# A change to a kernel

A Trainium2 kernel in raw Bass. Each change is traced through the code before it is run; then its result is given, and at the end why.

## The inputs

From the reference program:

~~~python
kernel_name = 'mk_prb_d1_jaxref_r8_51bd08'
~~~

The reference program's inputs, by name, type and shape:

~~~text
L0_attn_x: float32 [16, 256, 128]
L0_attn_W_q: float32 [128, 128]
L0_attn_W_k: float32 [128, 128]
L0_attn_W_v: float32 [128, 128]
L0_attn_W_o: float32 [128, 128]
L0_attn_gn_weight: float32 [128]
L0_attn_gn_bias: float32 [128]
L0_ffn_norm_w: float32 [128]
L0_ffn_w_macro: float32 [4, 128]
L0_ffn_w_micro: float32 [4, 2, 128]
L0_ffn_w1: float32 [8, 256, 128]
L0_ffn_w2: float32 [8, 128, 256]
~~~

## The kernel

This version passes the check below. Parts that the changes do not touch are left out, as marked.

~~~python
from contextlib import ExitStack
import concourse.bass as bass
from concourse import mybir
F32 = mybir.dt.float32
F32R = mybir.dt.float32r
ALU = mybir.AluOpType
ACT = mybir.ActivationFunctionType
AX_X = mybir.AxisListType.X
P = 128
B, T, D = 16, 256, 128
H = 16
DH = D // H
GH = 4
G = H // GH
TB = T // P
ITEM = 512
TI = ITEM // P
NI = B * T // ITEM
SLOTS = 2 * NI
E = 8
NG, PG = 4, 2
F = 256
FC = F // P
K = E * FC
LAG = 3
RING = 4
NR = NG + E
# ... lines 28 to 43 stand in the diff
GN_OPS = 10
def constants():
    import numpy as np
    c = np.zeros((P, NCONST), np.float32)
    def put(name, a):
        lo, hi = CONST[name]
        c[:, lo:hi] = np.asarray(a, np.float64).reshape(a.shape[0], -1)
# ... lines 51 to 60 left out
    put("kdecay", g ** -t)
    q = g ** t / np.sqrt(DH)
    mask = ((head % GH)[:, None, None] == np.arange(GH)[None, :, None]).astype(float)
    put("qdecay", mask * q[:, None, :])
# ... lines 65 to 71 stand in the diff
def wait(eng, sem, value):
    if isinstance(value, int) and value <= 0:
        return
    eng.wait_ge(sem, value)
def program(nc, x, w_q, w_k, w_v, w_o, gn_weight, gn_bias, norm_w, w_macro, w_micro, w1, w2, const, out):
    z_dram = nc.dram_tensor("z_rounds", (2 * NI * ITEM, D), F32, kind="Internal").ap()
    xa_dram = nc.dram_tensor("x_plus_attn", (B * T, D), F32, kind="Internal").ap()
    c_dram = nc.dram_tensor("combine", (SLOTS * E * TI, P), F32, kind="Internal").ap()
    x_rows = x.rearrange("b t d -> (b t) d")
    out_rows = out.rearrange("b t d -> (b t) d")
    def item_rows(rows, i):
        return rows[bass.ds(i * ITEM, ITEM), :].rearrange("(t p) d -> p t d", p=P)
    def batch_rows(rows, b):
        return rows[bass.ds(b * T, T), :].rearrange("(t p) d -> p t d", p=P)
    with ExitStack() as ctx:
        def sb(name, shape, dt=F32):
            return ctx.enter_context(nc.sbuf_tensor(name, shape, dt))
        def bank(name):
            return ctx.enter_context(nc.psum_tensor(name, [P, 512], F32))
        def sem(name):
            return ctx.enter_context(nc.semaphore(name))
        cst = sb("cst", [P, NCONST])
        def const_of(name):
            return cst[:, CONST[name][0]:CONST[name][1]]
        ident = const_of("ident")
        vecs = sb("vecs", [P, 3])
        norm_col, gnw_col, gnb_col = (vecs[:, n:n + 1] for n in range(3))
# ... lines 99 to 106 stand in the diff
        w2lo = sb("w2lo", [P, K, P], F32R)
        xall = sb("xall", [P, LNC, LNT, D])
        w1nat = sb("w1nat", [P, K, D])
        w2nat_sb = sb("w2nat", [P, E, F])
        w2nat = w2nat_sb[:]
        def w2nat_block(c):
            return w2nat_sb[:, c // FC, (c % FC) * P:(c % FC + 1) * P]
        stats = sb("stats", [P, LNC, LNT, 6])
        ln = sb("ln", [P, LNC, 6, LNT])
        zt = sb("zt", [P, TI, D])
        zn = sb("zn", [P, TI, D])
        ms = sb("ms", [P, 2, TI])
# ... lines 119 to 124 stand in the diff
        combine = sb("combine_tok", [P, NG, PG, TI])
        combine_T = sb("combine_T", [E * TI, P])
        cbc = sb("cbc", [P, 2, E, ITEM])
        hf = sb("hf", [P, RING, ITEM])
# ... lines 129 to 135 left out
        xt = sb("xt", [P, TB, D])
        xres = sb("xres", [P, TB, D])
# ... lines 138 to 141 left out
        vpad = sb("vpad", [P, TB, G, GH, GH, DH])
# ... lines 143 to 146 left out
        gst = sb("gst", [P, 6])
        gsq = sb("gsq", [P, 3])
        gmv = sb("gmv", [P, 2])
        ghm = sb("ghm", [P, 2])
        gv = sb("gv", [P, 4])
        ynT = sb("ynT", [P, T])
        xa_out = sb("xa_out", [P, TB, D])
# ... lines 154 to 159 stand in the diff
        s_rnat = sem("s_rnat")
        s_w1nat = sem("s_w1nat")
        s_w2nat = sem("s_w2nat")
        s_xall = [sem(f"s_xall{n}") for n in range(LNC)]
        s_zt = sem("s_zt")
        s_xt = sem("s_xt")
        s_xres = sem("s_xres")
# ... lines 167 to 169 left out
        s_z_stored = sem("s_z_stored")
        s_xa_stored = sem("s_xa_stored")
        s_c_stored = sem("s_c_stored")
        s_wtp = sem("s_wtp")
# ... lines 174 to 180 stand in the diff
        s_ms = sem("s_ms")
        s_rstd = sem("s_rstd")
        s_zn = sem("s_zn")
# ... lines 184 to 189 stand in the diff
        s_tanh = sem("s_tanh")
        s_cT = sem("s_cT")
        s_cT_sb = sem("s_cT_sb")
# ... lines 193 to 199 left out
        s_fin = sem("s_fin")
# ... lines 201 to 212 left out
        s_A = sem("s_A")
        s_av = sem("s_av")
        s_gn = sem("s_gn")
        s_gn_ps = sem("s_gn_ps")
        s_gn_mean = sem("s_gn_mean")
        s_gn_ms = sem("s_gn_ms")
        s_gn_pow = sem("s_gn_pow")
        s_yn = sem("s_yn")
        s_wo = sem("s_wo")
        s_wo_sb = sem("s_wo_sb")
        s_zero = sem("s_zero")
        def slots_of(eng, slot, pairs_alone=0):
# ... lines 225 to 233 left out
            slot(SLOTS - 1, 1, second=True, last=True)
        block = ctx.enter_context(nc.Block())
        @block.sync
        def _(sp):
# ... lines 238 to 258 stand in the diff
                rows = c_dram[bass.ds(j * (E * TI), E * TI), :]
                sp.dma_start(rows, combine_T[:]).then_inc(s_c_stored, 16)
                wait(sp, s_prod, prods)
                sp.wait_ge(s_c_stored, at(j, 16, 16))
# ... lines 263 to 269 stand in the diff
                    sp.wait_ge(s_xa_stored, (i - NI) * 32 + 32)
                    sp.dma_start(xa_in[:], item_rows(xa_dram, i - NI)).then_inc(s_xa_in, 16)
            def finish_store(i, second):
                if second:
                    sp.wait_ge(s_fin_out, at(i - NI, 1, 1))
                else:
# ... lines 276 to 298 stand in the diff
            sp.wait_ge(s_xa_stored, 16 * B)
# ... lines 300 to 324 stand in the diff
                wait(pe, s_cT_sb, at(j, 1, 0))
                for t in range(TI):
                    mm = pe.transpose(pp[:, t * P:(t + 1) * P], zn[:, t, :], ident)
# ... lines 328 to 339 stand in the diff
                pe.transpose(pp[0:E * TI, 0:P], combine[:].rearrange("p g k t -> p (g k t)"), ident)\
                    .then_inc(s_cT, 1)
            def expert_up(i, par, k):
                if k == 0:
                    pe.wait_ge(s_zlo, at(i, 1, 1))
                wait(pe, s_hhi, at(i, K, k - 1))
# ... lines 346 to 348 left out
                pe.matmul(o, w1hi[:, k, :], zlo[:, par, :], start=False, stop=True).then_inc(s_up, 1)
            def expert_down(i, k):
                e, first = k // FC, k % FC == 0
                pe.wait_ge(s_hlo, at(i, K, k + 1))
                if first:
                    wait(pe, s_prod, at(i, E, e - 1))
                o = down[e % 2][:, :]
                pe.matmul(o, w2hi[:, k, :], hhi[:, k % RING, :], start=first, stop=False)
                pe.matmul(o, w2lo[:, k, :], hhi[:, k % RING, :], start=False, stop=False)
                pe.matmul(o, w2hi[:, k, :], hlo[:, k % RING, :], start=False, stop=not first)\
                    .then_inc(s_down, 1)
            def finish(i, par):
                pe.wait_ge(s_acc, at(i, E - 1, E - 1))
                pe.wait_ge(s_logit_sb, at(i, 1, 1) if isinstance(i, int) and i == SLOTS - 1 else at(i, 1, 2))
                for t in range(TI):
# ... lines 364 to 377 stand in the diff
                for t in range(TB):
                    mm = pe.matmul(m0[:, t * T:(t + 1) * T], xT[:, t * P:(t + 1) * P],
                                   wT[:, 1:3, :].rearrange("p a n -> p (a n)"), start=True, stop=True)
                mm.then_inc(s_vk, 1)
            def ret_state(i):
                pe.wait_ge(s_k0, at(i, 1, 1))
                pe.wait_ge(s_v_sb, at(i, V_COPIES, V_COPIES))
                pe.wait_ge(s_qk_sb, at(i, QK_OPS, QK_OPS))
                pe.matmul(m1[:, 0:P], k0[:], v0[:], start=True, stop=True).then_inc(s_state, 1)
            def ret_score(i, t, g):
                o = (m0, m1)[g % 2]
                if t == 0 and g == 1:
                    pe.wait_ge(s_state_sb, at(i, 1, 1))
                n = t * G + g
                if n >= 2:
                    pe.wait_ge(s_A, at(i, TB * G, n - 1))
                rows = slice(32 * g, 32 * g + 32)
                pe.matmul(o[:, :], kT[rows, t * P:(t + 1) * P], qblk[rows, :, t * P:(t + 1) * P],
                          start=True, stop=True, tile_position=(32 * g, 0)).then_inc(s_score, 1)
            def ret_av(i, t):
# ... lines 398 to 404 stand in the diff
                    for g in range(G):
                        mm = pe.matmul(yy[32 * g:32 * g + 32, t * P:(t + 1) * P],
                                       vpad[:, t, g, h, :, :].rearrange("p a b -> p (a b)"),
                                       A[:, t, g, h, :], start=(t == 0 and h == 0), stop=(h == GH - 1),
                                       tile_position=(0, 32 * g), skip_group_check=True)
# ... lines 410 to 426 stand in the diff
                    if k >= LAG:
                        expert_down(i, k - LAG)
                    elif not first:
                        expert_down(i - 1, k - LAG + K)
                    if k == 0:
                        ret_transpose(i)
                    if k == 1:
                        ret_qk(i)
# ... lines 435 to 466 stand in the diff
            act.dma_start(rnat[0:NG, :], w_macro).then_inc(s_rnat, 16)
            act.dma_start(rnat[NG:NR, :], w_micro.rearrange("g e d -> (g e) d")).then_inc(s_rnat, 16)
            act.dma_start(vecs[:, 0:1], norm_w.rearrange("(p o) -> p o", o=1)).then_inc(s_vecs, 16)
            act.dma_start(vecs[:, 1:2], gn_weight.rearrange("(p o) -> p o", o=1)).then_inc(s_vecs, 16)
# ... lines 471 to 492 stand in the diff
                act.activation(rt[:, 7, :], rt[:, 3, :], ACT.Abs).then_inc(s_tanh, 1)
                act.wait_ge(s_tanh, at(j, 3, 2))
                act.activation(rt[:, 8, :], rt[:, 7, :], ACT.Tanh, scale=0.5).then_inc(s_tanh, 1)
            def prep_combine(j):
                act.wait_ge(s_cT, at(j, 1, 1))
                wait(act, s_c_stored, at(j, 16, 0))
                act.activation(combine_T[:], pp[0:E * TI, 0:P], ACT.Copy).then_inc(s_cT_sb, 1)
            def hidden(i, k):
                act.wait_ge(s_up, at(i, K, k + 1))
                wait(act, s_hlo, at(i, K, k + 1 - RING))
                act.activation(hf[:, k % RING, :], up[k % 2][:, :], ACT.Silu).then_inc(s_hf, 1)
                wait(act, s_down, at(i, K, k + 1 - RING))
                act.activation(hhi[:, k % RING, :], up[k % 2][:, :], ACT.Silu).then_inc(s_hhi, 1)
            def ret_xT(i):
                act.wait_ge(s_xT, at(i, 1, 1))
                wait(act, s_vk, at(i, 1, 0))
                act.activation(xT[:], m0[:, 0:T], ACT.Copy).then_inc(s_xT_sb, 1)
            def ret_v(i):
                act.wait_ge(s_vk, at(i, 1, 1))
                wait(act, s_av, at(i, TB, 0))
                for t in range(TB):
                    src = m0[:, t * T + P:(t + 1) * T].rearrange("p (g h d) -> p g h d", g=G, h=GH)
                    flat = vpad[:, t].rearrange("p g h a d -> p g (h a) d")[:, :, ::GH + 1, :]
                    act.activation(flat, src, ACT.Copy).then_inc(s_v_sb, 1)
                act.activation(v0[:], m0[:, P:T], ACT.Copy).then_inc(s_v_sb, 1)
            def ret_norm(i):
                act.wait_ge(s_gn, at(i, GN_OPS, GN_OPS))
# ... lines 520 to 529 stand in the diff
                    if k == 0:
# ... lines 531 to 589 stand in the diff
                dve.wait_ge(s_ms, at(j, 2, 1))
                dve.tensor_scalar(ms[:, 1, :], ms[:, 0, :], 1.0 / D, RMS_EPS, ALU.mult, ALU.add)\
                    .then_inc(s_ms, 1)
            def prep_low(j, par):
                dve.wait_ge(s_zhi, at(j, 1, 1))
                dve.scalar_tensor_tensor(out=zlo[:, par, :], in0=pp[:, :], scalar=norm_col,
                                         in1=zhi[:, par, :].bitcast(F32), op0=ALU.mult, op1=ALU.subtract)\
# ... lines 597 to 603 stand in the diff
                return rt[:, n, 0:TI]
            def wide(ap):
                return ap.unsqueeze(2).broadcast_to([P, TI, NG])
            def router(j, part):
                m = logit[:, :, 0:NG]
                u = logit[:, :, NG:NR].rearrange("p t (g k) -> p t g k", k=PG)
                def need(n):
                    dve.wait_ge(s_router, at(j, ROUTER_OPS, n))
                if part == 0:
                    dve.wait_ge(s_logit_sb, at(j, 1, 1))
# ... lines 614 to 690 left out
            def finish(i, second):
                dve.wait_ge(s_fin, at(i, 1, 1))
                dve.wait_ge(s_base, at(i, 16, 16))
                dve.wait_ge(s_z_stored, (i + LNC) * 16)
                flat = res[:].rearrange("p t d -> p (t d)")
                dve.tensor_tensor(flat, pp[:, :], base[:].rearrange("p t d -> p (t d)"), ALU.add)\
                    .then_inc(s_fin_sum, 1)
                if second:
                    dve.wait_ge(s_fin_sum, at(i, 1, 1))
                    dve.wait_ge(s_xa_in, at(i - NI, 16, 16))
                    dve.tensor_tensor(flat, flat, xa_in[:].rearrange("p t d -> p (t d)"), ALU.add)\
                        .then_inc(s_fin_out, 1)
# ... lines 703 to 708 left out
                dve.tensor_tensor(q1[:], m1[:, P:T], const_of("qdecay_plain"), ALU.mult).then_inc(s_qk_sb, 1)
                dve.tensor_tensor(kT[:], m1[:, T:2 * T], const_of("kdecay"), ALU.mult).then_inc(s_qk_sb, 1)
            def ret_k0(i):
                dve.wait_ge(s_v_sb, at(i, V_COPIES, V_COPIES))
                dve.tensor_tensor(k0[:], m0[:, 0:P], const_of("kdecay_tok"), ALU.mult).then_inc(s_k0, 1)
            def ret_state(i):
                dve.wait_ge(s_state, at(i, 1, 1))
                dve.tensor_tensor(state[:], m1[:, 0:P], const_of("headmask"), ALU.mult)\
                    .then_inc(s_state_sb, 1)
            def ret_mask(i, n):
                dve.wait_ge(s_score, at(i, TB * G, n + 1))
                t, g = n // G, n % G
                src = (m0, m1)[g % 2][:, :].rearrange("p (h q) -> p h q", h=GH)
                dve.tensor_tensor(A[:, t, g], src, const_of("causal").unsqueeze(1).broadcast_to([P, GH, P]),
                                  ALU.mult).then_inc(s_A, 1)
            def ret_stats(i):
                dve.wait_ge(s_av, at(i, TB, TB))
                dve.bn_stats(gst[:], yy[:, 0:T]).then_inc(s_gn, 1)
                dve.wait_ge(s_gn, at(i, GN_OPS, 1))
                me, ve, mo, vo = gst[:, 1:2], gst[:, 2:3], gst[:, 4:5], gst[:, 5:6]
                dve.tensor_scalar(ghm[:, 0:1], me, mo, 0.5, ALU.add, ALU.mult).then_inc(s_gn, 1)
                dve.tensor_tensor(gsq[:, 0:1], me, me, ALU.mult).then_inc(s_gn, 1)
                dve.tensor_scalar(gsq[:, 1:2], ve, vo, 1.0 / T, ALU.add, ALU.mult).then_inc(s_gn, 1)
                dve.wait_ge(s_gn, at(i, GN_OPS, 3))
                dve.scalar_tensor_tensor(out=gsq[:, 2:3], in0=mo, scalar=mo, in1=gsq[:, 0:1],
                                         op0=ALU.mult, op1=ALU.add).then_inc(s_gn, 1)
                dve.wait_ge(s_gn, at(i, GN_OPS, 5))
                dve.scalar_tensor_tensor(out=ghm[:, 1:2], in0=gsq[:, 2:3], scalar=0.5, in1=gsq[:, 1:2],
# ... lines 737 to 743 stand in the diff
                dve.scalar_tensor_tensor(out=gv[:, 1:2], in0=gmv[:, 1:2], scalar=LN_EPS, in1=gv[:, 0:1],
                                         op0=ALU.add, op1=ALU.subtract).then_inc(s_gn, 1)
            def ret_affine(i):
                dve.wait_ge(s_gn_pow, at(i, 1, 1))
                dve.tensor_tensor(gv[:, 2:3], gst[:, 0:1], gnw_col, ALU.mult).then_inc(s_gn, 1)
                dve.wait_ge(s_gn, at(i, GN_OPS, 9))
                dve.tensor_tensor(gst[:, 1:2], gmv[:, 0:1], gv[:, 2:3], ALU.mult).then_inc(s_gn_ms, 1)
                dve.wait_ge(s_gn_ms, at(i, 1, 1))
                dve.tensor_tensor(gv[:, 3:4], gnb_col, gst[:, 1:2], ALU.subtract).then_inc(s_gn, 1)
            def ret_residual(i):
# ... lines 754 to 766 stand in the diff
                    if k % 2 == 0:
                        if k >= 4:
# ... lines 769 to 823 stand in the diff
                if e > 1:
# ... lines 825 to 848 stand in the diff
        "L0_attn_gn_bias", "L0_ffn_norm_w", "L0_ffn_w_macro", "L0_ffn_w_micro", "L0_ffn_w1", "L0_ffn_w2"]
def kernel(**inputs):
# ... lines 851 to 866 left out
~~~

## The check

Each version is built for the chip and then run in the instruction-level simulator with its race detector on. The run must end, and the outputs must be finite and agree with the reference within bounds. A version can fail by a data race, a semaphore race, a deadlock, NaN or inf, wrong values, a read of memory that it has not written, or a refusal by the build. The simulator fills memory that was never written with NaN and refuses most reads of bytes that still belong to an earlier tile.

## Change 1, to the kernel above

~~~diff
--- before.py
+++ after.py
@@ -28,16 +28,19 @@
 LN_EPS = 1e-5
 RMS_EPS = 1e-6
 TOPK_EPS = 1e-9
-LNC = 4
+LNC = NI
 LNT = B * T // P // LNC
 CONST = {}
 _at = 0
-for _name, _w in (("ident", P), ("causal", P), ("headmask", P), ("headmean", P), ("kdecay_tok", P),
-                  ("kdecay", T), ("qdecay", GH * T), ("qdecay_plain", P),
-                  ("earlier", NG * NG), ("wins_needed", NG), ("minus_half", 64)):
+for _name, _w in (("ident", P), ("earlier", NG * NG), ("wins_needed", NG), ("minus_half", 8),
+                  ("qdecay", GH * T), ("kdecay", T), ("kdecay_tok", P), ("qdecay_plain", P),
+                  ("headmask", P), ("causal", P), ("headmean", P)):
     CONST[_name] = (_at, _at + _w)
     _at += _w
 NCONST = _at
+NFIRST = CONST["qdecay"][0]
+WGROUPS = 2 + 2 * K // 4
+LN_BEFORE = 3
 ROUTER_OPS = 24
 V_COPIES = 3
 QK_OPS = 3
@@ -65,7 +68,7 @@
     put("qdecay_plain", q[:, P:T])
     put("earlier", np.tile((np.arange(NG)[:, None] > np.arange(NG)[None, :]).astype(float)[None], (P, 1, 1)))
     put("wins_needed", np.tile(np.arange(NG)[None] - 1.0, (P, 1)))
-    put("minus_half", np.full((P, 64), -0.5))
+    put("minus_half", np.full((P, 8), -0.5))
     return c
 def at(i, per_slot, nth):
     return i * per_slot + nth
@@ -99,8 +102,8 @@
         wnat = sb("wnat", [P, 4, D])
         rnat = sb("rnat", [NR, D])
         wT = sb("wT", [P, 4, D])
-        rhi = sb("rhi", [P, NR], F32R)
-        rlo = sb("rlo", [P, NR], F32R)
+        rhi = sb("rhi", [P, P], F32R)
+        rlo = sb("rlo", [P, P], F32R)
         w1hi = sb("w1hi", [P, K, P], F32R)
         w1lo = sb("w1lo", [P, K, P], F32R)
         w2hi = sb("w2hi", [P, K, P], F32R)
@@ -119,6 +122,7 @@
         rstd = sb("rstd", [P, TI])
         zhi = sb("zhi", [P, 2, ITEM], F32R)
         zlo = sb("zlo", [P, 2, ITEM], F32R)
+        lgT = sb("lgT", [P, ITEM])
         logit = sb("logit", [P, TI, NR])
         rt = sb("rt", [P, 24, TI * NG])
         beats = sb("beats", [P, 3, TI, NG, NG])
@@ -154,6 +158,8 @@
         up = [bank(f"up{n}") for n in range(2)]
         down = [bank(f"down{n}") for n in range(2)]
         m0, m1, pp, yy = bank("m0"), bank("m1"), bank("pp"), bank("yy")
+        wbank = up + down
+        s_const0 = sem("s_const0")
         s_const = sem("s_const")
         s_vecs = sem("s_vecs")
         s_wnat = sem("s_wnat")
@@ -174,7 +180,7 @@
         s_whi = sem("s_whi")
         s_wlo = sem("s_wlo")
         s_ln = sem("s_ln")
-        s_ln_chain = sem("s_ln_chain")
+        s_ln_step = sem("s_ln_step")
         s_ln_var = sem("s_ln_var")
         s_ln_pow = sem("s_ln_pow")
         s_sq = sem("s_sq")
@@ -184,6 +190,8 @@
         s_zT = sem("s_zT")
         s_zhi = sem("s_zhi")
         s_zlo = sem("s_zlo")
+        s_lgT = sem("s_lgT")
+        s_lgT_sb = sem("s_lgT_sb")
         s_logit = sem("s_logit")
         s_logit_sb = sem("s_logit_sb")
         s_router = sem("s_router")
@@ -238,21 +246,21 @@
             x_pieces = x_rows.rearrange("(c t p) d -> c p t d", c=LNC, p=P)
             z_pieces = z_dram[0:B * T, :].rearrange("(c t p) d -> c p t d", c=LNC, p=P)
             sp.dma_start(xall[:, 0], x_pieces[0]).then_inc(s_xall[0], 16)
-            sp.dma_start(cst[:], const).then_inc(s_const, 16)
+            sp.dma_start(cst[:, 0:NFIRST], const[:, 0:NFIRST]).then_inc(s_const0, 16)
             for n, w in enumerate((w_q, w_k, w_v, w_o)):
                 sp.dma_start(wnat[:, n, :], w).then_inc(s_wnat, 16)
-            for n in range(1, LNC):
+            sp.dma_start(xall[:, 1], x_pieces[1]).then_inc(s_xall[1], 16)
+            sp.dma_start(cst[:, NFIRST:], const[:, NFIRST:]).then_inc(s_const, 16)
+            for n in range(2, LNC):
                 sp.dma_start(xall[:, n], x_pieces[n]).then_inc(s_xall[n], 16)
-            for n in range(LNC):
+            sp.dma_start(xres[:], batch_rows(x_rows, 0)).then_inc(s_xres, 16)
+            def store_piece(n):
                 sp.wait_ge(s_ln, n + 1)
                 sp.dma_start(z_pieces[n], xall[:, n]).then_inc(s_z_stored, 16)
-            sp.wait_ge(s_z_stored, 16 * LNC)
-            sp.dma_start(zt[:], item_rows(z_dram, 0)).then_inc(s_zt, 16)
-            sp.dma_start(xt[:], batch_rows(z_dram, 0)).then_inc(s_xt, 16)
-            sp.dma_start(xres[:], batch_rows(x_rows, 0)).then_inc(s_xres, 16)
-            def load_item(j, i_done):
-                wait(sp, s_zn, at(j, 1, 0))
-                wait(sp, s_z_stored, (i_done + LNC) * 16)
+            store_piece(0)
+            def load_item(j, stored):
+                sp.wait_ge(s_zn, at(j, 1, 0))
+                sp.wait_ge(s_z_stored, stored * 16)
                 sp.dma_start(zt[:], item_rows(z_dram, j)).then_inc(s_zt, 16)
             def spread(j, par, prods):
                 sp.wait_ge(s_cT_sb, at(j, 1, 1))
@@ -263,7 +271,8 @@
                 flat = rows.rearrange("(o r) p -> o (r p)", o=1).broadcast_to([P, E * ITEM])
                 sp.dma_start(cbc[:, par].rearrange("p e t -> p (e t)"), flat).then_inc(s_cbc, 16)
             spread(0, 0, 0)
-            load_item(1, 0)
+            for n in range(1, LN_BEFORE):
+                store_piece(n)
             def finish_loads(i, second):
                 sp.dma_start(base[:], item_rows(z_dram, i)).then_inc(s_base, 16)
                 if second:
@@ -276,23 +285,31 @@
                     sp.wait_ge(s_fin_sum, at(i, 1, 1))
                 dst = item_rows(out_rows, i - NI) if second else item_rows(z_dram, i + NI)
                 sp.dma_start(dst, res[:]).then_inc(s_z_stored, 16)
+            def store_retention(b):
+                sp.wait_ge(s_wo_sb, at(b, 1, 1))
+                sp.dma_start(batch_rows(xa_dram, b), xa_out[:]).then_inc(s_xa_stored, 16)
             def slot(i, par, first=False, second=False, last=False):
                 if not first:
                     finish_loads(i - 1, second)
                 if not last:
                     sp.wait_ge(s_xT, at(i, 1, 1))
+                    if first:
+                        sp.wait_ge(s_z_stored, 16)
                     sp.dma_start(xt[:], batch_rows(z_dram, i + 1)).then_inc(s_xt, 16)
-                    if not (isinstance(i, int) and i == SLOTS - 2):
-                        load_item(i + 2, 0 if first else i - 1)
                 if not first:
+                    store_retention(i - 1)
+                    sp.dma_start(xres[:], batch_rows(x_rows, i)).then_inc(s_xres, 16)
+                if not last and not (isinstance(i, int) and i == SLOTS - 2):
+                    load_item(i + 2, LN_BEFORE if first else LNC + i - 1)
+                if first:
+                    for n in range(LN_BEFORE, LNC):
+                        store_piece(n)
+                else:
                     finish_store(i - 1, second)
                 if not last:
                     spread(i + 1, 1 - par, at(i, E, 0))
-                sp.wait_ge(s_wo_sb, at(i, 1, 1))
-                sp.dma_start(batch_rows(xa_dram, i), xa_out[:]).then_inc(s_xa_stored, 16)
-                if not last:
-                    sp.dma_start(xres[:], batch_rows(x_rows, i + 1)).then_inc(s_xres, 16)
             slots_of(sp, slot, pairs_alone=1)
+            store_retention(B - 1)
             finish_loads(SLOTS - 1, True)
             finish_store(SLOTS - 1, True)
             sp.wait_ge(s_z_stored, 16 * (LNC + SLOTS))
@@ -300,25 +317,25 @@
             sp.wait_ge(s_c_stored, 16 * SLOTS)
         @block.tensor
         def _(pe):
-            pe.wait_ge(s_const, 16)
-            pe.wait_ge(s_wnat, 64)
-            for n in range(4):
-                mm = pe.transpose(up[0][:, n * P:(n + 1) * P], wnat[:, n, :], ident)
-            mm.then_inc(s_wtp, 1)
-            pe.wait_ge(s_rnat, 32)
-            pe.transpose(up[1][:, 0:NR], rnat[:, :], ident[0:NR, 0:NR]).then_inc(s_wtp, 1)
-            for grp in range(2 * K // 4):
-                if grp == 0:
-                    pe.wait_ge(s_w1nat, 16)
-                if grp == K // 4:
-                    pe.wait_ge(s_w2nat, 16)
-                pe.wait_ge(s_whi, grp + 1)
-                if grp >= 1:
-                    pe.wait_ge(s_wlo, grp)
-                for n in range(4):
-                    c = grp * 4 + n
-                    src = w1nat[:, c, :] if c < K else w2nat_block(c - K)
-                    mm = pe.transpose(up[grp % 2][:, n * P:(n + 1) * P], src, ident)
+            pe.wait_ge(s_const0, 16)
+            def weights(n):
+                o = wbank[n % 4]
+                if n >= 4:
+                    pe.wait_ge(s_whi, n - 3)
+                    wait(pe, s_wlo, n - 4)
+                if n == 0:
+                    pe.wait_ge(s_wnat, 64)
+                    for m in range(4):
+                        mm = pe.transpose(o[:, m * P:(m + 1) * P], wnat[:, m, :], ident)
+                elif n == 1:
+                    pe.wait_ge(s_rnat, 32)
+                    mm = pe.transpose(o[:, 0:NR], rnat[:, :], ident[0:NR, 0:NR])
+                else:
+                    pe.wait_ge(s_w1nat if n < 2 + K // 4 else s_w2nat, 16)
+                    for m in range(4):
+                        c = (n - 2) * 4 + m
+                        src = w1nat[:, c, :] if c < K else w2nat_block(c - K)
+                        mm = pe.transpose(o[:, m * P:(m + 1) * P], src, ident)
                 mm.then_inc(s_wtp, 1)
             def prep_transpose(j, par):
                 pe.wait_ge(s_zn, at(j, 1, 1))
@@ -328,12 +345,13 @@
                 mm.then_inc(s_zT, 1)
             def prep_logits(j, par):
                 pe.wait_ge(s_zlo, at(j, 1, 1))
+                pe.matmul(pp[:, :], rhi[:], zhi[:, par, :], start=True, stop=False)
+                pe.matmul(pp[:, :], rlo[:], zhi[:, par, :], start=False, stop=False)
+                pe.matmul(pp[:, :], rhi[:], zlo[:, par, :], start=False, stop=True).then_inc(s_lgT, 1)
+            def prep_logits_back(j):
+                pe.wait_ge(s_lgT_sb, at(j, 1, 1))
                 for t in range(TI):
-                    o = pp[:, t * NR:(t + 1) * NR]
-                    hi, lo = zhi[:, par, t * P:(t + 1) * P], zlo[:, par, t * P:(t + 1) * P]
-                    pe.matmul(o, hi, rhi[:], start=True, stop=False)
-                    pe.matmul(o, hi, rlo[:], start=False, stop=False)
-                    mm = pe.matmul(o, lo, rhi[:], start=False, stop=True)
+                    mm = pe.transpose(pp[:, t * P:(t + 1) * P], lgT[:, t * P:(t + 1) * P], ident)
                 mm.then_inc(s_logit, 1)
             def prep_combine(j):
                 pe.wait_ge(s_router, at(j, ROUTER_OPS, ROUTER_OPS))
@@ -364,14 +382,17 @@
                     mm = pe.transpose(pp[:, t * P:(t + 1) * P], acc[:, par, t * P:(t + 1) * P], ident)
                 mm.then_inc(s_fin, 1)
             def ret_transpose(i):
-                pe.wait_ge(s_xt, at(i, 16, 16))
-                wait(pe, s_gn_mean, at(i, 1, 0))
+                if isinstance(i, int) and i == 0:
+                    pe.wait_ge(s_ln, 1)
+                else:
+                    pe.wait_ge(s_xt, at(i - 1, 16, 16))
+                wait(pe, s_A, at(i, TB * G, 0))
+                src = xall[:, 0] if isinstance(i, int) and i == 0 else xt
                 for t in range(TB):
-                    mm = pe.transpose(m0[:, t * P:(t + 1) * P], xt[:, t, :], ident)
+                    mm = pe.transpose(m0[:, t * P:(t + 1) * P], src[:, t, :], ident)
                 mm.then_inc(s_xT, 1)
             def ret_qk(i):
                 pe.wait_ge(s_xT_sb, at(i, 1, 1))
-                wait(pe, s_wo_sb, at(i, 1, 0))
                 pe.matmul(m1[:, 0:T], wT[:, 0, :], xT[:], start=True, stop=True)
                 pe.matmul(m1[:, T:2 * T], wT[:, 1, :], xT[:], start=True, stop=True).then_inc(s_qk, 1)
             def ret_vk(i):
@@ -398,7 +419,7 @@
                 pe.wait_ge(s_A, at(i, TB * G, (t + 1) * G))
                 o = yy[:, t * P:(t + 1) * P]
                 if t == 0:
-                    wait(pe, s_yn, at(i, 1, 0))
+                    wait(pe, s_wo_sb, at(i, 1, 0))
                 else:
                     pe.matmul(o, state[:], q1[:], start=True, stop=False, skip_group_check=True)
                 for h in range(GH):
@@ -410,17 +431,29 @@
                 mm.then_inc(s_av, 1)
             def ret_head_mean(i):
                 pe.wait_ge(s_gn, at(i, GN_OPS, 6))
-                pe.matmul(m0[:, 0:2], const_of("headmean"), ghm[:], start=True, stop=True)\
+                pe.matmul(yy[:, T:T + 2], const_of("headmean"), ghm[:], start=True, stop=True)\
                     .then_inc(s_gn_ps, 1)
             def ret_out(i):
                 pe.wait_ge(s_yn, at(i, 1, 1))
                 for t in range(TB):
-                    mm = pe.matmul(m1[:, t * P:(t + 1) * P], ynT[:, t * P:(t + 1) * P], wT[:, 3, :],
+                    mm = pe.matmul(yy[:, T + t * P:T + (t + 1) * P], ynT[:, t * P:(t + 1) * P], wT[:, 3, :],
                                    start=True, stop=True)
                 mm.then_inc(s_wo, 1)
+            for n in range(4):
+                weights(n)
             prep_transpose(0, 0)
+            weights(4)
+            weights(5)
             prep_logits(0, 0)
+            weights(6)
+            weights(7)
+            prep_logits_back(0)
+            weights(8)
+            weights(9)
             prep_combine(0)
+            pe.wait_ge(s_whi, WGROUPS)
+            pe.wait_ge(s_wlo, WGROUPS - 1)
+            pe.wait_ge(s_const, 16)
             def slot(i, par, first=False, second=False, last=False):
                 for k in range(K):
                     expert_up(i, par, k)
@@ -435,32 +468,33 @@
                     if k == 2:
                         ret_vk(i)
                     if k == 3:
-                        if not last:
+                        ret_state(i)
+                    if k == 4 and not first:
+                        ret_out(i - 1)
+                    if not last:
+                        if k == 4:
                             prep_transpose(i + 1, 1 - par)
-                        ret_state(i)
-                    if 4 <= k < 8:
-                        n = 2 * (k - 4)
-                        ret_score(i, n // G, n % G)
-                        ret_score(i, (n + 1) // G, (n + 1) % G)
-                    if k == 5 and not last:
-                        prep_logits(i + 1, 1 - par)
-                    if k == 7:
+                        if k == 6:
+                            prep_logits(i + 1, 1 - par)
+                        if k == 7:
+                            prep_logits_back(i + 1)
+                    if k == 9 and not first:
+                        finish(i - 1, 1 - par)
+                    if 5 <= k < 5 + TB * G:
+                        ret_score(i, (k - 5) // G, (k - 5) % G)
+                    if k == 10:
                         ret_av(i, 0)
-                    if k == 8 and not first:
-                        finish(i - 1, 1 - par)
-                    if k == 9:
+                    if k == 14:
                         ret_av(i, 1)
-                    if k == 12 and not last:
+                    if k == 13 and not last:
                         if not first:
                             pe.wait_ge(s_fin_sum, at(i, 1, 0))
                         prep_combine(i + 1)
-                    if k == 12:
-                        ret_head_mean(i)
-                    if k == 15:
-                        ret_out(i)
+                ret_head_mean(i)
             slots_of(pe, slot)
             for k in range(K - LAG, K):
                 expert_down(SLOTS - 1, k)
+            ret_out(B - 1)
             finish(SLOTS - 1, 1)
         @block.scalar
         def _(act):
@@ -471,22 +505,26 @@
             act.dma_start(vecs[:, 2:3], gn_bias.rearrange("(p o) -> p o", o=1)).then_inc(s_vecs, 16)
             act.dma_start(w1nat[:], w1.rearrange("e (c p) d -> p (e c) d", p=P)).then_inc(s_w1nat, 16)
             act.dma_start(w2nat, w2.rearrange("e d f -> d e f")).then_inc(s_w2nat, 16)
-            act.wait_ge(s_wtp, 1)
-            act.activation(wT[:].rearrange("p a n -> p (a n)"), up[0][:, :], ACT.Copy).then_inc(s_whi, 1)
-            for grp in range(1 + 2 * K // 4):
-                act.wait_ge(s_wtp, grp + 2)
-                if grp == 0:
-                    act.activation(rhi[:], up[1][:, 0:NR], ACT.Copy).then_inc(s_whi, 1)
-                    continue
-                c = (grp - 1) * 4
-                dst = w1hi[:, c:c + 4, :] if c < K else w2hi[:, c - K:c - K + 4, :]
-                act.activation(dst.rearrange("p a n -> p (a n)"), up[(grp - 1) % 2][:, :], ACT.Copy)\
-                    .then_inc(s_whi, 1)
-            act.wait_ge(s_vecs, 48)
+            def weights(n):
+                act.wait_ge(s_wtp, n + 1)
+                if n == 0:
+                    dst, src = wT[:].rearrange("p a n -> p (a n)"), wbank[0][:, :]
+                elif n == 1:
+                    act.wait_ge(s_zero, 2)
+                    dst, src = rhi[:, 0:NR], wbank[1][:, 0:NR]
+                else:
+                    c = (n - 2) * 4
+                    dst = (w1hi[:, c:c + 4, :] if c < K else w2hi[:, c - K:c - K + 4, :])\
+                        .rearrange("p a n -> p (a n)")
+                    src = wbank[n % 4][:, :]
+                act.activation(dst, src, ACT.Copy).then_inc(s_whi, 1)
             def prep_high(j, par):
                 act.wait_ge(s_zT, at(j, 1, 1))
                 wait(act, s_up, at(j, K, -K))
                 act.activation(zhi[:, par, :], pp[:, :], ACT.Copy, scale=norm_col).then_inc(s_zhi, 1)
+            def prep_logits(j):
+                act.wait_ge(s_lgT, at(j, 1, 1))
+                act.activation(lgT[:], pp[:, :], ACT.Copy).then_inc(s_lgT_sb, 1)
             def router_tanh(j):
                 act.wait_ge(s_router, at(j, ROUTER_OPS, 5))
                 act.activation(rt[:, 6, :], rt[:, 5, :], ACT.Tanh, scale=0.5).then_inc(s_tanh, 1)
@@ -520,10 +558,20 @@
                 wait(act, s_wo, at(i, 1, 0))
                 act.activation(ynT[:], yy[:, 0:T], ACT.Identity, scale=gv[:, 2:3], bias=gv[:, 3:4])\
                     .then_inc(s_yn, 1)
-            act.wait_ge(s_zero, 1)
+            for n in range(4):
+                weights(n)
+            act.wait_ge(s_vecs, 48)
             prep_high(0, 0)
+            weights(4)
+            weights(5)
+            prep_logits(0)
+            weights(6)
+            weights(7)
             router_tanh(0)
+            weights(8)
+            weights(9)
             prep_combine(0)
+            act.wait_ge(s_zero, 3)
             def slot(i, par, first=False, second=False, last=False):
                 for k in range(K):
                     hidden(i, k)
@@ -531,59 +579,60 @@
                         ret_xT(i)
                     if k == 2:
                         ret_v(i)
+                    if k == 1 and not first:
+                        ret_norm(i - 1)
                     if not last:
-                        if k == 3:
+                        if k == 4:
                             prep_high(i + 1, 1 - par)
                         if k == 6:
+                            prep_logits(i + 1)
+                        if k == 9:
                             router_tanh(i + 1)
-                        if k == 12:
+                        if k == 13:
                             prep_combine(i + 1)
-                    if k == 13:
-                        ret_norm(i)
             slots_of(act, slot)
+            ret_norm(B - 1)
         @block.vector
         def _(dve):
-            dve.memset(vpad[:].rearrange("p t g h a d -> p (t g h a d)"), 0.0).then_inc(s_zero, 1)
-            s_chain = s_ln_chain
-            done = [0]
-            def link(ins):
-                done[0] += 1
-                ins.then_inc(s_chain, 1)
-                return done[0]
-            for c in range(LNC):
+            ops = LNT + 6
+            def layernorm(c):
+                def need(n):
+                    dve.wait_ge(s_ln_step, at(c, ops, n))
                 dve.wait_ge(s_xall[c], 16)
                 for t in range(LNT):
-                    n = link(dve.bn_stats(stats[:, c, t, :], xall[:, c, t, :]))
-                dve.wait_ge(s_chain, n)
-                st = [stats[:, c, :, f] for f in range(6)]
-                mean2, diff, m2, sq, var, mean = (ln[:, c, f, :] for f in range(6))
-                link(dve.tensor_tensor(mean2, st[1], st[4], ALU.add))
-                link(dve.tensor_tensor(diff, st[1], st[4], ALU.subtract))
-                n = link(dve.tensor_tensor(m2, st[2], st[5], ALU.add))
-                dve.wait_ge(s_chain, n)
-                link(dve.tensor_scalar(mean, mean2, 0.5, None, ALU.mult))
-                link(dve.tensor_tensor(sq, diff, diff, ALU.mult))
-                n = link(dve.tensor_scalar(m2, m2, 1.0 / D, LN_EPS, ALU.mult, ALU.add))
-                dve.wait_ge(s_chain, n)
-                dve.scalar_tensor_tensor(out=var, in0=sq, scalar=0.25, in1=m2, op0=ALU.mult, op1=ALU.add)\
+                    dve.bn_stats(stats[:, c, t, :], xall[:, c, t, :]).then_inc(s_ln_step, 1)
+                me, ve, mo, vo = (stats[:, c, :, f] for f in (1, 2, 4, 5))
+                mean2, diff, v2, sq, var, mean = (ln[:, c, f, :] for f in range(6))
+                need(LNT)
+                dve.tensor_tensor(diff, me, mo, ALU.subtract).then_inc(s_ln_step, 1)
+                dve.tensor_tensor(v2, ve, vo, ALU.add).then_inc(s_ln_step, 1)
+                dve.tensor_tensor(mean2, me, mo, ALU.add).then_inc(s_ln_step, 1)
+                need(LNT + 2)
+                dve.tensor_tensor(sq, diff, diff, ALU.mult).then_inc(s_ln_step, 1)
+                dve.tensor_scalar(v2, v2, 1.0 / D, LN_EPS, ALU.mult, ALU.add).then_inc(s_ln_step, 1)
+                need(LNT + 5)
+                dve.scalar_tensor_tensor(out=var, in0=sq, scalar=0.25, in1=v2, op0=ALU.mult, op1=ALU.add)\
                     .then_inc(s_ln_var, 1)
-                xc = xall[:, c]
-                n = link(dve.tensor_tensor(xc, xc, mean.unsqueeze(2).broadcast_to([P, LNT, D]), ALU.subtract))
-                dve.wait_ge(s_chain, n)
+                dve.tensor_scalar(mean, mean2, 0.5, None, ALU.mult).then_inc(s_ln_step, 1)
+                need(LNT + 6)
                 dve.wait_ge(s_ln_pow, c + 1)
-                dve.tensor_tensor(xc, xc, mean2.unsqueeze(2).broadcast_to([P, LNT, D]), ALU.mult)\
-                    .then_inc(s_ln, 1)
-            dve.wait_ge(s_whi, 2)
-            dve.tensor_tensor(rlo[:], up[1][:, 0:NR], rhi[:].bitcast(F32), ALU.subtract).then_inc(s_wlo, 1)
-            for grp in range(2 * K // 4):
-                c = grp * 4
-                hi, lo = (w1hi, w1lo) if c < K else (w2hi, w2lo)
-                c %= K
-                dve.wait_ge(s_whi, grp + 3)
-                dve.tensor_tensor(lo[:, c:c + 4, :].rearrange("p a n -> p (a n)"), up[grp % 2][:, :],
-                                  hi[:, c:c + 4, :].bitcast(F32).rearrange("p a n -> p (a n)"),
-                                  ALU.subtract).then_inc(s_wlo, 1)
-            dve.wait_ge(s_vecs, 48)
+                for t in range(LNT):
+                    last = dve.tensor_scalar(xall[:, c, t, :], xall[:, c, t, :], ln[:, c, 5, t:t + 1],
+                                             ln[:, c, 0, t:t + 1], ALU.subtract, ALU.mult)
+                last.then_inc(s_ln, 1)
+            def weights(n):
+                dve.wait_ge(s_whi, n + 1)
+                c = (n - 2) * 4
+                if n == 1:
+                    dst, src, hi = rlo[:, 0:NR], wbank[1][:, 0:NR], rhi[:, 0:NR]
+                else:
+                    his, los = (w1hi, w1lo) if c < K else (w2hi, w2lo)
+                    dst, hi = (a[:, c % K:c % K + 4, :].rearrange("p a n -> p (a n)") for a in (los, his))
+                    src = wbank[n % 4][:, :]
+                dve.tensor_tensor(dst, src, hi.bitcast(F32), ALU.subtract).then_inc(s_wlo, 1)
+            dve.memset(rhi[:].bitcast(F32), 0.0).then_inc(s_zero, 1)
+            dve.memset(rlo[:].bitcast(F32), 0.0).then_inc(s_zero, 1)
+            dve.memset(vpad[:].rearrange("p t g h a d -> p (t g h a d)"), 0.0).then_inc(s_zero, 1)
             def prep_mean_square(j):
                 dve.wait_ge(s_sq, at(j, 1, 1))
                 dve.tensor_reduce(ms[:, 0, :], zn[:], AX_X, ALU.add).then_inc(s_ms, 1)
@@ -597,7 +646,8 @@
                     .then_inc(s_zlo, 1)
             def prep_logits(j):
                 dve.wait_ge(s_logit, at(j, 1, 1))
-                dve.tensor_copy(logit[:].rearrange("p t c -> p (t c)"), pp[:, 0:TI * NR]).then_inc(s_logit_sb, 1)
+                dve.tensor_copy(logit[:], pp[:, :].rearrange("p (t c) -> p t c", t=TI)[:, :, 0:NR])\
+                    .then_inc(s_logit_sb, 1)
             def row(n):
                 return rt[:, n, :].rearrange("p (t g) -> p t g", t=TI)
             def one(n):
@@ -737,7 +787,7 @@
                                          op0=ALU.mult, op1=ALU.add).then_inc(s_gn, 1)
             def ret_var(i):
                 dve.wait_ge(s_gn_ps, at(i, 1, 1))
-                dve.tensor_copy(gmv[:], m0[:, 0:2]).then_inc(s_gn_mean, 1)
+                dve.tensor_copy(gmv[:], yy[:, T:T + 2]).then_inc(s_gn_mean, 1)
                 dve.wait_ge(s_gn_mean, at(i, 1, 1))
                 dve.tensor_tensor(gv[:, 0:1], gmv[:, 0:1], gmv[:, 0:1], ALU.mult).then_inc(s_gn, 1)
                 dve.wait_ge(s_gn, at(i, GN_OPS, 7))
@@ -754,13 +804,29 @@
                 dve.wait_ge(s_wo, at(i, 1, 1))
                 dve.wait_ge(s_xres, at(i, 16, 16))
                 wait(dve, s_xa_stored, at(i, 16, 0))
-                dve.tensor_tensor(xa_out[:].rearrange("p t d -> p (t d)"), m1[:, 0:T],
+                dve.tensor_tensor(xa_out[:].rearrange("p t d -> p (t d)"), yy[:, T:2 * T],
                                   xres[:].rearrange("p t d -> p (t d)"), ALU.add).then_inc(s_wo_sb, 1)
+            layernorm(0)
             prep_mean_square(0)
+            dve.wait_ge(s_zero, 3)
+            for n in range(1, 4):
+                weights(n)
+            dve.wait_ge(s_vecs, 48)
             prep_low(0, 0)
+            weights(4)
+            weights(5)
+            layernorm(1)
             prep_logits(0)
-            for part in range(5):
-                router(0, part)
+            router(0, 0)
+            weights(6)
+            router(0, 1)
+            weights(7)
+            router(0, 2)
+            weights(8)
+            router(0, 3)
+            weights(9)
+            router(0, 4)
+            layernorm(2)
             def slot(i, par, first=False, second=False, last=False):
                 for k in range(K):
                     low(i, k)
@@ -769,55 +835,65 @@
                             weigh(i, par, (k - 4) // 2)
                         elif not first:
                             weigh(i - 1, 1 - par, E - 2 + k // 2)
-                    if k == 0 and not last:
+                    if k == 0 and not first:
+                        ret_var(i - 1)
+                    if k == 1 and not last:
                         prep_mean_square(i + 1)
                     if k == 1:
+                        if not first:
+                            ret_affine(i - 1)
                         ret_qk(i)
                     if k == 2:
                         ret_k0(i)
                     if k == 3:
+                        ret_state(i)
+                    if k == 4:
                         if not last:
                             prep_low(i + 1, 1 - par)
-                        ret_state(i)
-                    if 4 <= k < 8:
-                        ret_mask(i, 2 * (k - 4))
-                        ret_mask(i, 2 * (k - 4) + 1)
+                        if not first:
+                            ret_residual(i - 1)
+                    if 5 <= k < 5 + TB * G:
+                        ret_mask(i, k - 5)
                     if not last:
-                        if k == 5:
+                        if k == 7:
                             prep_logits(i + 1)
-                        if 6 <= k < 11:
-                            router(i + 1, k - 6)
-                    if k == 8 and not first:
+                        if 8 <= k < 13:
+                            router(i + 1, k - 8)
+                    if k == 9 and not first:
                         finish(i - 1, second)
-                    if k == 10:
-                        ret_stats(i)
-                    if k == 12:
-                        ret_var(i)
-                    if k == 13:
-                        ret_affine(i)
-                    if k == 15:
-                        ret_residual(i)
+                    if first and k >= 4 and k % 2 == 1 and LN_BEFORE + (k - 5) // 2 < LNC:
+                        layernorm(LN_BEFORE + (k - 5) // 2)
+                ret_stats(i)
             slots_of(dve, slot)
+            ret_var(B - 1)
+            ret_affine(B - 1)
             weigh(SLOTS - 1, 1, E - 2)
             weigh(SLOTS - 1, 1, E - 1)
+            ret_residual(B - 1)
             finish(SLOTS - 1, True)
         @block.gpsimd
         def _(pool):
             half = const_of("minus_half")
-            pool.wait_ge(s_const, 16)
-            for c in range(LNC):
+            pool.wait_ge(s_const0, 16)
+            def layernorm(c):
                 pool.wait_ge(s_ln_var, c + 1)
+                pool.wait_ge(s_ln_step, at(c, LNT + 6, LNT + 6))
                 pool.tensor_tensor(ln[:, c, 0, :], ln[:, c, 4, :], half[:, 0:LNT], ALU.pow)\
                     .then_inc(s_ln_pow, 1)
+            def source(j):
+                return xall[:, j] if isinstance(j, int) and j < 2 else zt
             def prep_square(j):
-                pool.wait_ge(s_zt, at(j, 16, 16))
+                if isinstance(j, int) and j < 2:
+                    pool.wait_ge(s_ln, j + 1)
+                else:
+                    pool.wait_ge(s_zt, at(j - 2, 16, 16))
                 wait(pool, s_zT, at(j, 1, 0))
-                pool.tensor_tensor(zn[:], zt[:], zt[:], ALU.mult).then_inc(s_sq, 1)
+                pool.tensor_tensor(zn[:], source(j)[:], source(j)[:], ALU.mult).then_inc(s_sq, 1)
             def prep_norm(j):
                 pool.wait_ge(s_ms, at(j, 2, 2))
                 pool.tensor_tensor(rstd[:], ms[:, 1, :], half[:, 0:TI], ALU.pow).then_inc(s_rstd, 1)
                 pool.wait_ge(s_rstd, at(j, 1, 1))
-                pool.tensor_tensor(zn[:], zt[:], rstd[:].unsqueeze(2).broadcast_to([P, TI, D]), ALU.mult)\
+                pool.tensor_tensor(zn[:], source(j)[:], rstd[:].unsqueeze(2).broadcast_to([P, TI, D]), ALU.mult)\
                     .then_inc(s_zn, 1)
             def add(i, par, e):
                 pool.wait_ge(s_prod, at(i, E, e + 1))
@@ -825,24 +901,30 @@
                     pool.wait_ge(s_acc, at(i, E - 1, e - 1))
                 pool.tensor_tensor(acc[:, par, :], acc[:, par, :], prod[:, e % 2, :], ALU.add)\
                     .then_inc(s_acc, 1)
+            layernorm(0)
             prep_square(0)
             prep_norm(0)
+            for c in range(1, LN_BEFORE):
+                layernorm(c)
+            def group_norm(b):
+                pool.wait_ge(s_gn, at(b, GN_OPS, 8))
+                pool.tensor_tensor(gst[:, 0:1], gv[:, 1:2], half[:, 0:1], ALU.pow).then_inc(s_gn_pow, 1)
             def slot(i, par, first=False, second=False, last=False):
                 if not last:
                     prep_square(i + 1)
                 if not first:
+                    group_norm(i - 1)
                     add(i - 1, 1 - par, E - 2)
                 if not last:
                     prep_norm(i + 1)
                 if not first:
                     add(i - 1, 1 - par, E - 1)
                 for e in range(1, E - 2):
-                    if e == E - 3:
-                        pool.wait_ge(s_gn, at(i, GN_OPS, 8))
-                        pool.tensor_tensor(gst[:, 0:1], gv[:, 1:2], half[:, 0:1], ALU.pow)\
-                            .then_inc(s_gn_pow, 1)
+                    if first:
+                        layernorm(LN_BEFORE + e - 1)
                     add(i, par, e)
             slots_of(pool, slot)
+            group_norm(B - 1)
             add(SLOTS - 1, 1, E - 2)
             add(SLOTS - 1, 1, E - 1)
 _INS = ["L0_attn_x", "L0_attn_W_q", "L0_attn_W_k", "L0_attn_W_v", "L0_attn_W_o", "L0_attn_gn_weight",
~~~

### Trace

1. The hunks, in order.
 - Constants: LNC goes 4→8, so LNT=4. The cst columns are reordered, NFIRST = 128+16+4+8 = 156, WGROUPS = 10, LN_BEFORE = 3.
 - Buffers: rhi and rlo widen to [P,P]. lgT is new. wbank aliases the four up/down banks. s_const0, s_ln_step, s_lgT and s_lgT_sb are new.
 - sync: the const load is split. z pieces are stored one by one on s_z_stored. xt, zt and xres loads and the xa store move.
 - tensor: weights rotate over four banks. Logits are computed transposed, then turned back through lgT. yy takes the head mean and the output product. The slot schedule shifts.
 - scalar, vector, gpsimd: matching moves. Layernorm 3..7 runs inside slot 0, and items 0 and 1 are read from xall.

2. Constants. PE and Pool wait `s_const0, 16`. They use ident and minus_half, both below column 156. The DVE router constants are ordered behind `s_logit`, which PE raises after its s_const0 wait. The late columns first matter in ret_qk, after PE's `pe.wait_ge(s_const, 16)`. half is read at most 4 wide on the printed lines, against width 8. Closed.

3. Layernorm counts. Each piece makes 4 bn_stats, then diff, v2, mean2 (7), sq, v2 (9), mean (10). `need(LNT + 5)` = 9 precedes var. Pool waits step 10 before it overwrites ln[:,c,0], so mean has already read mean2. `need(LNT + 6)` and s_ln_pow precede the two pointer scalars. Closed.

4. Weight banks. weights(5) reuses bank 1 after whi≥2 and wlo≥1, meaning rhi and rlo are both read out. weights(9) waits whi≥6 and wlo≥5, which covers group 5. At the end whi is 10 and wlo is 9. The rhi padding is zeroed before ACT writes (`s_zero, 2`), and rlo's before DVE writes (`s_zero, 3`). Closed.

5. Could the preamble deadlock? PE weights(6) and (7) need wlo 2 and 3, which DVE gives before prep_low. DVE weights(8) needs ACT past router_tanh(0), which needs s_router 5. The router parts are left out, so which part reaches 5 is not visible. In the first version ACT asked for it at k=6, when DVE ran part 0. No cycle shows.

6. Slot 0 layernorms. DVE runs pieces 3..7 at k=5,7,9,11,13. Pool runs pow(3) before add(0,1), pow(4) before add(0,2), and so on. pow(4) follows add(0,1), which needs weigh(1) at k=6, before DVE reaches k=7. pow(7) follows add(0,4), whose weigh is at k=12. Closed.

7. z_dram ordering. The SP queue issues `store_piece(0)`, then spread(0,0,0), then store_piece(1) and (2). All three do `.then_inc(s_z_stored, 16)`. Slot 0 then runs `if first: sp.wait_ge(s_z_stored, 16)` and loads xt from batch 1, rows 256..511, which is piece 0. Is piece 0 known to be complete when pieces 1 and 2 are issued? store_piece waits only s_ln. The spread between them waits s_cT_sb, which counts ACT's copy into combine_T, and s_c_stored, which counts another transfer. Nothing waits on s_z_stored before piece 1 starts, so up to 48 counts are outstanding when 16 is awaited.

8. The Trainium skill's DMA page says completion is not FIFO per issuing engine. It also says that with two DMAs in flight on one semaphore, a lower threshold can be met by the later one's engine increments. Here pieces 1 and 2 can supply counts toward 16 while part of piece 0 is still being written. The wait can be met by different increments, and the xt load can read unlanded rows. This is a fault that no printed line closes.

9. The other waits on this semaphore. load_item(2, 3) waits 48 with exactly three stores issued. In slot 1, load_item(3, 8) waits 128 with exactly eight. In slot 8 it waits 15·16 with 8+7 issued. DVE finish(0) waits 128 before finish_store(0) can be issued. All are exact. s_xa_stored≥32 in slot 9 is below the total, but each store waits for the previous one through DVE's residual wait. Only the 16 is inexact.

10. xt, zt and xres. xt for batch 1 raises s_xt to 16, and ret_transpose(1) waits at(0,16,16)=16. zt for item 2 gives 16, and prep_square(2) waits 16. xres(i) reaches 16(i+1) for ret_residual(i). Closed.

11. yy. ret_head_mean writes columns 256..257 after s_gn 6, so bn_stats has finished. ret_out(i-1) waits s_yn, behind both the DVE copy and the ACT read. ret_av(i,0) waits s_wo_sb≥i, behind the residual read. m0 and m1 are protected by `wait(pe, s_A, at(i, TB * G, 0))`. Closed.

12. pp in slot i. PE runs prep_transpose(i+1) at k=4, logits at 6, back at 7, and finish(i-1) at 9. DVE reads pp in prep_logits(i+1) at k=7, giving s_logit_sb = i+2. PE's finish(i-1) waits at(i-1,1,2) = i+1. Does another wait cover the difference? Before the change, ret_score(7) at k=7 waited for mask 5 (DVE k=6), after the DVE copy at k=5.

13. Now the last score before finish is n=3 at k=8, waiting s_A≥2, which is mask 1 at DVE k=6. expert_down(6) at PE k=9 waits hlo 7 (DVE k=6) and prod 2 (weigh 1, k=6). s_acc concerns slot i-1. None of these lies after DVE's k=7 copy. PE may therefore write pp while DVE still reads logits: a second fault, an unordered access in PSUM, first met in slot 1.

14. Weighing. There are two faults. The s_z_stored wait of 16, with three unserialised stores on one semaphore, stands in slot 0 and is met first. The pp overwrite by finish, first in slot 1, is a data race and the close alternative, should the detector treat one queue's increments as ordered. The forecast is a semaphore race on s_z_stored.

Verdict before the run: it fails with a semaphore race (chance of passing: 15 in 100).

### Result

The version failed with a data race.

~~~text
PsumBankConflict: PSUM bank conflict (core 0): DVE READ(pp) and the earlier PE WRITE(pp) both use PSUM bank 6, partitions 0-31, and nothing orders them: the earlier instruction is PE instruction #285 and engine DVE is only synchronized with PE instructions through #268.
Prior Instruction I-919 :  PE Matmult out=[dt.float32@pp_set+384:[[512, 128], [1, 128]]] in=[dt.float32@cst_set:[[2076, 128], [1, 128]], dt.float32@acc_set+384:[[1024, 128], [1, 128]]] start_tensor_calc=True stop_tensor_calc=True is_transpose=True tile_size=(128, 128) tile_position=(0, 0)  update:S[s_fin]++1
Current Instruction I-3657 : DVE TensorCopy wait:S[s_logit]>=R[DVE_tmp_3552] out=[dt.float32@logit_set:[[48, 128], [1, 48]]] in=[dt.float32@pp_set:[[512, 128], [128, 4], [1, 12]]]  update:S[s_logit_sb]++1
~~~

## Trying a fix

Steps 12 and 13 found it: DVE's `TensorCopy` into `logit`, waiting on `s_logit`, meets PE's `s_fin` transpose in `pp`, bank 6. `finish` must await one more `s_logit_sb`, capped at SLOTS. Steps 7 to 9's inexact wait for 16 moves before pieces 1 and 2.

~~~diff
--- before.py
+++ after.py
@@ -272,4 +272,5 @@
                 sp.dma_start(cbc[:, par].rearrange("p e t -> p (e t)"), flat).then_inc(s_cbc, 16)
             spread(0, 0, 0)
+            sp.wait_ge(s_z_stored, 16)
             for n in range(1, LN_BEFORE):
                 store_piece(n)
@@ -294,6 +295,4 @@
                 if not last:
                     sp.wait_ge(s_xT, at(i, 1, 1))
-                    if first:
-                        sp.wait_ge(s_z_stored, 16)
                     sp.dma_start(xt[:], batch_rows(z_dram, i + 1)).then_inc(s_xt, 16)
                 if not first:
@@ -378,5 +377,5 @@
             def finish(i, par):
                 pe.wait_ge(s_acc, at(i, E - 1, E - 1))
-                pe.wait_ge(s_logit_sb, at(i, 1, 1) if isinstance(i, int) and i == SLOTS - 1 else at(i, 1, 2))
+                pe.wait_ge(s_logit_sb, SLOTS if isinstance(i, int) and i >= SLOTS - 2 else at(i, 1, 3))
                 for t in range(TI):
                     mm = pe.transpose(pp[:, t * P:(t + 1) * P], acc[:, par, t * P:(t + 1) * P], ident)
~~~

In slot i, `finish(i - 1)` now waits for i+2, the count that DVE's k=7 copy gives before PE's k=9. The last two finishes wait for SLOTS, so no count is unreachable. SP has only piece 0 outstanding on `s_z_stored` when it awaits 16, and loads xt later. DVE's k=7 needs nothing from PE's k=9, so no cycle appears. A later fault hidden behind slot 1 is the remaining risk; the recounted waits on yy, m0, m1 and z_dram hold. Chance of passing: 84 in 100.

The patched version passed the check.

The pass confirms the patch as a whole; the patched version was not run on a chip. The `finish` guard cures the reported race, and gives up starting PE's transposes ahead of DVE's copy. The moved `s_z_stored` wait was not tested alone. The "inexact wait for 16" is no shown fault: `spread(0, 0, 0)` already waits `s_c_stored`, and by the inference below the moved wait adds no order to that. The guard could equally stand in `slot`, under `if not last`.

## Why change 1 failed

The rule comes from the code's counts: a writer of a shared bank must be ordered after the newest read of it, by its own wait or by another, and `at(i, 1, 2)` names the copy before that one. Before the change, PE's k=7 score stood behind a mask that DVE ran after its k=5 copy, so another wait supplied the order. A chip would be harmed: the logits can be overwritten before they are read, and the Trainium skill's PSUM page says that simultaneous access by two engines to one bank and quadrant is an error.

The trace in hindsight. Steps 12 and 13 derived the reported fault correctly. Step 14 went wrong: it ranked the `s_z_stored` wait of 16 from steps 7 and 8 first. The reported run got past slot 0 to a `finish`, which slot 0 never calls, so that wait was not refused. The printed code already showed pp written with no wait covering DVE's copy, a fault that needs no view on DMA completion.

Step 8 also went wrong in saying that no printed line closes the wait of 16, and step 7 in concluding that up to 48 counts are outstanding there. `spread(0, 0, 0)` stands between `store_piece(0)` and `store_piece(1)`: it stores the 32 rows of `combine_T` and waits `s_c_stored` for the full 16. By the Trainium skill's DMA page a 32-row transfer uses all 16 engines, and each engine's increment lands only after every earlier write from that engine. Piece 0 should therefore have landed before piece 1 is issued. For a chip this is inferred from the page; not run. The patched version moves the wait, so its pass does not decide the point.

To carry over. When a reschedule moves two users of a shared PSUM bank, recompute the count that the later writer awaits and check that it names the newest read, or that another wait still covers that read, since an unrelated wait may have supplied the order before. Before calling a shared DMA semaphore a fault, look between the transfers for a full wait on another transfer that was issued after the first on the same queue and on all the same engines.
